# A change to a kernel

A Trainium2 kernel in raw Bass. Each change is traced through the code before it is run; then its result is given, and at the end why.

## The inputs

The reference program's inputs, by name, type and shape:

~~~text
L0_attn_x: float32 [1, 2048, 128]
L0_attn_Wq: float32 [128, 128]
L0_attn_Wk: float32 [128, 128]
L0_attn_Wv: float32 [128, 128]
L0_attn_Wqkv: float32 [384, 128]
L0_attn_bqkv: float32 [384]
L0_attn_Wop: float32 [32, 128]
L0_attn_W2: float32 [1, 32]
L0_attn_b2: float32 [1]
L0_ffn_Wqkv: float32 [6, 128, 3072]
L0_ffn_q_scale: float32 [6, 64]
L0_ffn_k_scale: float32 [6, 64]
L0_ffn_Wo: float32 [6, 1024, 128]
L0_ffn_ln_g: float32 [6, 128]
L0_ffn_ln_b: float32 [6, 128]
L0_ffn_W1: float32 [6, 128, 682]
L0_ffn_b1: float32 [6, 682]
L0_ffn_W2: float32 [6, 341, 128]
L0_ffn_b2: float32 [6, 128]
~~~

## The kernel

This version passes the check below. Parts that the changes do not touch are left out, as marked.

~~~python
from contextlib import ExitStack
import concourse.bass as bass
from concourse import mybir
F32 = mybir.dt.float32
BF16 = mybir.dt.bfloat16
ALU = mybir.AluOpType
ACT = mybir.ActivationFunctionType
AX = mybir.AxisListType.X
P = 128
L = 2048
D = 128
HALF = D // 2
TILES = L // P
DEPTH = 6
HEADS = 16
DH = 64
PAIRS = HEADS // 2
INNER = HEADS * DH
WIN = 32
WINS = P // WIN
SLOTS = 2 * WIN
HID = int(D * 4 * 2 / 3)
HCH = (HID + P - 1) // P
UNITS = DEPTH * TILES
EPS = 1e-5
QK_SCALE = 8.0
NEG = -1e30
LX, LP, LS, LO, LF, LG = 0, 1, 2, 3, 4, 6
ITERS = (UNITS + LG) // 2
FIRST, LAST = LG // 2 + 1, UNITS // 2
GH = 4
GD = D // GH
LEARNED = 32
WINDOWS = (32.0, 64.0, 128.0, 256.0)
BIG = 1e18
class Step:
    def __init__(self, i, j, block, fixed):
        self.i, self.s, self.j, self.base, self.fixed = i, i * 2 + j, j, block * UNITS, fixed
    def on(self, lag):
        return not self.fixed or 0 <= self.s - lag < UNITS
    def unit(self, lag):
        return self.s - lag
    def par(self, lag):
        return (self.j - lag) % 2
    def tile(self, lag):
        return (self.s - lag) % TILES
    def layer(self, lag):
        return (self.s - lag) // TILES
    def count(self, lag, back=0):
        return self.base + (self.s - lag - back + 1)
    def count2(self, lag, back=0):
        return self.i + (self.base // 2 + (self.j - lag - back) // 2 + 1)
def wait(eng, sem, value):
    if isinstance(value, int) and value <= 0:
        return
    eng.wait_ge(sem, value)
def settled(eng, sem):
    eng.wait_ge(sem, 1)
def steps(eng, block, body):
    def both(i, fixed):
        for j in range(2):
            body(Step(i, j, block, fixed))
    for i in range(FIRST):
        both(i, True)
    with eng.Fori(FIRST, LAST) as i:
        both(i, False)
    for i in range(LAST, ITERS):
        both(i, True)
def build(nc, x, fWqkv, fqs, fks, fWo, fg, fb, fW1, fb1, fW2, fb2,
# ... lines 70 to 72 left out
    with ctx:
        def sb(name, shape, dt=F32):
            return ctx.enter_context(nc.sbuf_tensor(name, shape, dt))
        def sem(name):
            return ctx.enter_context(nc.semaphore(name))
        x_res = sb("x_res", [P, TILES, D])
        stream = sb("stream", [P, L + 2])
        rope = sb("rope", [P, TILES, 4 * DH])
        qk_gain = sb("qk_gain", [P, DEPTH, 4 * DH])
        mask = sb("mask", [P, TILES, SLOTS], BF16)
        ident = sb("ident", [P, P])
        ident_b = sb("ident_b", [P, P], BF16)
        decay = sb("decay", [P, 1])
        half_pow = sb("half_pow", [P, TILES])
        ln_g = sb("ln_g", [P, DEPTH])
        ln_b = sb("ln_b", [P, DEPTH])
# ... lines 89 to 97 left out
        ARENA = 28832
        arena = sb("arena", [P, ARENA])
        used = [0]
        def carve(n):
            a = arena[:, used[0]:used[0] + n]
            used[0] += n
            assert used[0] <= ARENA, used[0]
            return a
        v_win = [[carve(2 * PAIRS * DH) for _ in range(WINS)] for _ in range(2)]
        k_bd = carve(PAIRS * 2 * (WIN + P)).rearrange("p (c e t) -> p c e t", c=PAIRS, e=2)
        zeroed = used[0]
        xs = [carve(P) for _ in range(2)]
        xs2 = carve(P)
# ... lines 111 to 116 left out
        q_t = carve(INNER)
# ... lines 118 to 125 left out
        xn = carve(D)
        xn_t = carve(D)
        hb = carve(2 * 2 * HID).rearrange("p (b n) -> p b n", b=2)
        gelu = carve(2 * HID).rearrange("p (b n) -> p b n", b=2)
        hid = carve(2 * HCH * P).rearrange("p (b n) -> p b n", b=2)
        hid_t = carve(HCH * P)
        ss = carve(2 * HEADS)
# ... lines 133 to 137 left out
        mv1 = carve(2)
        rs1 = carve(1)
        ve1 = carve(1)
        used[0] = 0
# ... lines 142 to 168 left out
        def ln_out(n):
            return g_mask if n == 1 else ln_scratch
        A = ctx.enter_context(nc.psum_tensor("ps_a", [P, 1024], F32))
        T = [ctx.enter_context(nc.psum_tensor(f"ps_t{n}", [P, 512], F32)) for n in range(2)]
        S = ctx.enter_context(nc.psum_tensor("ps_s", [P, 1024], F32))
        H = [ctx.enter_context(nc.psum_tensor(f"ps_h{n}", [P, 512], F32)) for n in range(2)]
        def s_bank(k):
            return (A, S)[k // 2 % 2][:, k % 2 * 512:k % 2 * 512 + 512]
        def post_banks(g):
            return (T[0], T[1]) if g % 2 == 0 else (A[:, 0:512], A[:, 512:1024])
# ... lines 179 to 199 left out
        W_DMAS = 5
        STREAM0 = TILES + UNITS
        def stream_count(step, lag):
            return step.base // UNITS * STREAM0 + step.s - lag + 1
        block = ctx.enter_context(nc.Block())
        @block.sync
        def _(sp):
            for t0 in range(0, TILES, 4):
                sp.dma_start(x_res[:, t0:t0 + 4, :],
                             x[0].rearrange("(t p) d -> p t d", p=P)[:, t0:t0 + 4, :]).then_inc(x_in, 16)
            for dst, src in ((ident[:], c_ident), (rope[:], c_rope), (mask_in, c_mask),
                             (decay[:], c_decay), (ln_g[:], fg), (ln_b[:], fb), (b2_col[:], fb2)):
                sp.dma_start(dst, src).then_inc(const_in, 16)
            gain = qk_gain[:].rearrange("p l (a h d) -> p l a h d", a=4, h=2)
            for a, src in ((0, fqs), (2, fks)):
                row = src.rearrange("l (h d) -> l h d", h=2)
                sp.dma_start(qk_gain[:, :, a * DH:(a + 1) * DH], src.partition_broadcast(P)).then_inc(const_in, 16)
                for h in range(2):
                    sp.dma_start(gain[:, :, a + 1, h, :], row[:, 1 - h, :].partition_broadcast(P))\
                      .then_inc(const_in, 16)
            def load_layer(layer):
                par = layer % 2
                lay = bass.ds(layer, 1)
                sp.dma_start(w_qkv[:, bass.ds(par * 3 * INNER, 3 * INNER)],
                             fWqkv[lay].rearrange("a p n -> p (a n)")).then_inc(w_in, 16)
                sp.dma_start(w_o[:, bass.ds(par * PAIRS * D, PAIRS * D)].rearrange("p (c n) -> p c n", c=PAIRS),
                             fWo[lay].rearrange("a (c p) n -> p (a c) n", p=P)).then_inc(w_in, 16)
                sp.dma_start(w_1[:, bass.ds(par * 2 * HID, 2 * HID)],
                             fW1[lay].rearrange("a p n -> p (a n)")).then_inc(w_in, 16)
                sp.dma_start(w_2[:, bass.ds(par * HCH * D, HCH * D)].rearrange("p (c n) -> p c n", c=HCH),
                             fW2[lay].rearrange("a p c n -> p (a c) n")).then_inc(w_in, 16)
                sp.dma_start(b_1[:, bass.ds(par * 2 * HID, 2 * HID)],
                             fb1[lay].rearrange("a n -> (a n)").partition_broadcast(P)).then_inc(w_in, 16)
            def spread_v(blk, unit, par):
                count = blk * UNITS + unit
# ... lines 235 to 287 left out
        def _(pool):
            pool.memset(half_pow[:], -0.5).then_inc(misc_done, 1)
            def layer_norm_rstd(n):
                pool.wait_ge(ln_mv, n + 1)
                pool.tensor_scalar(rstd[:], mv[:, :, 1], EPS, None, ALU.add).then_inc(ln_rstd, 1)
                pool.wait_ge(ln_rstd, 2 * n + 1)
                pool.tensor_tensor(rstd[:], rstd[:], half_pow[:], ALU.pow).then_inc(ln_rstd, 1)
            def body(st):
                if st.on(LX):
                    if st.fixed and st.s == 0:
                        wait(pool, const_in, 16 * (7 + 6))
                    wait(pool, t1_k, st.count(LX, 2))
                    wait(pool, sw_k, st.count(LX, 2))
                    pool.tensor_tensor(table[st.par(LX)], rope[:, bass.ds(st.tile(LX), 1), :].rearrange("p a n -> p (a n)"),
                                       qk_gain[:, bass.ds(st.layer(LX), 1), :].rearrange("p a n -> p (a n)"),
                                       ALU.mult).then_inc(table_ready, 1)
                    pool.wait_ge(stream_ready, stream_count(st, LX))
                    wait(pool, proj_v, st.count(LX, 2))
                    pool.tensor_copy(xs[st.par(LX)], stream[:, bass.ds(st.tile(LX) * P, P)]).then_inc(xs_ready, 1)
                def swap_halves(n, raw_s, sw_s):
                    tab = table[st.par(LP)].rearrange("p (a h d) -> p a h d", a=4, h=2)[:, 2 * n + 1]
                    src = raw[n].rearrange("p (c h d) -> p c h d", h=2, d=DH // 2)
                    dst = swapped.rearrange("p (c h d) -> p c h d", h=2, d=DH // 2)
                    pool.wait_ge(raw_s, st.count(LP))
                    for h in range(2):
                        last = pool.tensor_tensor(dst[:, :, h, :], src[:, :, 1 - h, :],
                                                  tab[:, h:h + 1, :].to_broadcast([P, HEADS, DH // 2]), ALU.mult)
                    last.then_inc(sw_s, 1)
                def add_swapped(n, sw_s, t1_s, add_s):
                    pool.wait_ge(sw_s, st.count(LP))
                    pool.wait_ge(t1_s, st.count(LP))
                    pool.tensor_tensor(rot[n], rot[n], swapped, ALU.add).then_inc(add_s, 1)
                def inverse_norm(n, red_s, mx_s, rn_s):
                    settled(pool, misc_done)
                    pool.wait_ge(red_s, st.count(LP))
                    c = slice(n * HEADS, (n + 1) * HEADS)
                    pool.tensor_scalar(ss[:, c], ss[:, c], 1e-24, None, ALU.max).then_inc(mx_s, 1)
                    pool.wait_ge(mx_s, st.count(LP))
                    pool.tensor_tensor(rn[:, c], ss[:, c], half_pow[:, 0:HEADS], ALU.pow).then_inc(rn_s, 1)
                if st.on(LP):
                    swap_halves(0, raw_q, sw_q)
                if st.on(LP):
                    add_swapped(0, sw_q, t1_q, add_q)
                    inverse_norm(0, red_q, mx_q, rn_q)
                if st.on(LF):
                    pool.wait_ge(attn_res, st.count(LF))
                    wait(pool, f1_ps, st.count(LF, 1))
                    pool.tensor_copy(xs2, stream[:, bass.ds(st.tile(LF) * P, P)]).then_inc(xs2_ready, 1)
                if st.on(LP):
                    swap_halves(1, raw_k, sw_k)
                if st.on(LF):
                    settled(pool, misc_done)
                    pool.wait_ge(mv_done, st.count(LF))
                    pool.tensor_scalar(ve1, mv1[:, 1:2], EPS, None, ALU.add).then_inc(ve_done, 1)
                    pool.wait_ge(ve_done, st.count(LF))
                    pool.tensor_tensor(rs1, ve1, half_pow[:, 0:1], ALU.pow).then_inc(rs_done, 1)
                if st.on(LP):
                    add_swapped(1, sw_k, t1_k, add_k)
                    inverse_norm(1, red_k, mx_k, rn_k)
            pool.wait_ge(misc_done, 1)
            layer_norm_rstd(0)
            steps(pool, 0, body)
            layer_norm_rstd(1)
            layer_norm_rstd(2)
            steps(pool, 1, body)
        @block.vector
        def _(dve):
            def zero_blocks(n):
                dve.memset(arena[:, 0:zeroed], 0.0).then_inc(zero_done, 1)
            def layer_norm(n):
                for t in range(TILES):
                    last = dve.bn_stats(stats[:, t, :], x_res[:, t, :])
                last.then_inc(ln_stats, 1)
                dve.wait_ge(ln_stats, n + 1)
                for t in range(TILES):
                    last = dve.bn_aggr(mv[:, t, :], stats[:, t, :])
# ... lines 364 to 366 left out
                for t in range(TILES):
                    last = dve.tensor_scalar(ln_out(n)[:, t * D:(t + 1) * D], x_res[:, t, :], mv[:, t, 0:1],
                                             rstd[:, t:t + 1], ALU.subtract, ALU.mult)
                last.then_inc(ln_norm, 1)
            def post(n):
                for g in range(4):
                    dve.wait_ge(post_ps, 4 * n + g + 1)
                    for h, bank in enumerate(post_banks(g)):
                        dst = x_res[:, 4 * g:4 * g + 4, h * HALF:(h + 1) * HALF]
                        last = dve.scalar_tensor_tensor(dst, bank[:, 0:4 * HALF].rearrange("p (t d) -> p t d", t=4),
                                                        0.5, dst, ALU.mult, ALU.add)
                    last.then_inc(post_add, 1)
                dve.wait_ge(post_add, 4 * n + 4)
                for par in range(2):
                    dve.wait_ge(v_halo[par], 16 * UNITS * (n + 1))
            def body(st):
                def rotate(n, raw_s, ps_s, sq_s, t1_s, red_s):
                    tab = table[st.par(LP)][:, 2 * n * DH:(2 * n + 1) * DH]
                    dve.wait_ge(raw_s, st.count(LP))
                    dve.wait_ge(table_ready, st.count(LP))
                    wait(dve, ps_s, 2 * st.count(LS))
                    dve.tensor_tensor(rot[n].rearrange("p (h d) -> p h d", d=DH),
                                      raw[n].rearrange("p (h d) -> p h d", d=DH),
                                      tab.unsqueeze(1).to_broadcast([P, HEADS, DH]), ALU.mult).then_inc(t1_s, 1)
                    dve.wait_ge(sq_s, st.count(LP))
                    dve.tensor_reduce(ss[:, n * HEADS:(n + 1) * HEADS], square.rearrange("p (h d) -> p h d", d=DH),
                                      AX, ALU.add).then_inc(red_s, 1)
                def normalise(n, add_s, rn_s, rot_s):
                    dve.wait_ge(add_s, st.count(LP))
                    dve.wait_ge(rn_s, st.count(LP))
                    r = rot[n].rearrange("p (h d) -> p h d", d=DH)
                    dve.tensor_tensor(r, r, rn[:, n * HEADS:(n + 1) * HEADS].unsqueeze(2)
                                      .to_broadcast([P, HEADS, DH]), ALU.mult).then_inc(rot_s, 1)
                if st.on(LP):
                    rotate(0, raw_q, qt_ps, sq_q, t1_q, red_q)
                if st.on(LF):
                    dve.wait_ge(y1t_ps, st.count(LF))
                    t0 = st.tile(LF) * P
                    lo, hi = stream[0:HALF, bass.ds(t0, P)], stream[HALF:P, bass.ds(t0 + 1, P)]
                    dve.tensor_tensor(lo, H[0][0:HALF, 0:P], lo, ALU.add)
                    dve.tensor_tensor(hi, H[0][HALF:P, 0:P], hi, ALU.add).then_inc(attn_res, 1)
                if st.on(LG) and st.j == 0:
                    n = st.base // 2 + (st.s - LG) // 2 + 1
                    dve.wait_ge(gelu_done, n)
                    wait(dve, ht_ps, st.count(LG, 1))
                    dve.tensor_tensor(hid[:, :, 0:HID], hb[:, :, 0:HID], gelu, ALU.mult).then_inc(hid_done, 1)
                if st.on(LO):
                    dve.wait_ge(av_ps, st.count(LO))
                    dve.wait_ge(rsum_done, st.count(LO))
                    dve.tensor_tensor(o_tok.rearrange("p (h d) -> p h d", d=DH),
                                      S[:].rearrange("p (h d) -> p h d", d=DH),
                                      rsum[st.par(LO)].unsqueeze(2).to_broadcast([P, HEADS, DH]), ALU.mult)\
                       .then_inc(o_ready, 1)
                if st.on(LF):
                    dve.wait_ge(f1_ps, st.count(LF))
                    dve.bn_stats(st1, H[0][:, 0:D]).then_inc(bn_done, 1)
                    settled(dve, ln_stats)
                    dve.wait_ge(bn_done, st.count(LF))
                    dve.bn_aggr(mv1, st1).then_inc(mv_done, 1)
                if st.on(LP):
                    rotate(1, raw_k, kt_ps, sq_k, t1_k, red_k)
                if st.on(LF):
                    dve.wait_ge(rs_done, st.count(LF))
                    dve.tensor_scalar(xn, H[0][:, 0:D], mv1[:, 0:1], rs1, ALU.subtract, ALU.mult)\
                       .then_inc(xn_ready, 1)
                if st.on(LP):
                    normalise(0, add_q, rn_q, rot_q)
                if st.on(LS):
                    s3 = S[:].rearrange("p (h k) -> p h k", k=SLOTS)
                    dve.wait_ge(scores_ps, st.count(LS))
                    dve.tensor_reduce(smax, s3, AX, ALU.max).then_inc(max_done, 1)
                    dve.wait_ge(max_done, st.count(LS))
                    wait(dve, pt_ps, 2 * st.count(LO))
                    dve.tensor_tensor(prob.rearrange("p (h k) -> p h k", k=SLOTS), s3,
                                      smax.unsqueeze(2).to_broadcast([P, HEADS, SLOTS]), ALU.subtract)\
                       .then_inc(sub_done, 1)
                    for e in range(2):
                        r = slice(e * DH, (e + 1) * DH)
                        last = dve.tensor_scalar(k_bd[r, :, e, 0:WIN], k_bd[r, :, e, P:P + WIN], decay[r, :], None,
                                                 ALU.mult)
                    last.then_inc(halo, 1)
                if st.on(LG):
                    dve.wait_ge(y2t_ps, st.count(LG))
                    t0 = st.tile(LG) * P
                    lo, hi = stream[0:HALF, bass.ds(t0, P)], stream[HALF:P, bass.ds(t0 + 1, P)]
                    bias = bass.ds(st.layer(LG), 1)
                    dve.scalar_tensor_tensor(lo, H[1][0:HALF, 0:P], b2_col[0:HALF, bias], lo, ALU.add, ALU.add)
                    dve.scalar_tensor_tensor(hi, H[1][HALF:P, 0:P], b2_col[HALF:P, bias], hi, ALU.add, ALU.add)\
                       .then_inc(stream_ready, 1)
                if st.on(LS):
                    dve.wait_ge(exp_done, st.count(LS))
                    dve.tensor_reduce(ssum, prob.rearrange("p (h k) -> p h k", k=SLOTS), AX, ALU.add)\
                       .then_inc(sum_done, 1)
                    dve.wait_ge(sum_done, st.count(LS))
                    dve.reciprocal(rsum[st.par(LS)], ssum).then_inc(rsum_done, 1)
                if st.on(LF):
                    dve.wait_ge(h_ps, st.count(LF))
                    b = st.par(LF)
                    off = (st.layer(LF) % 2) * 2 * HID
                    dve.tensor_tensor(hb[:, b, 0:HID], H[0][:, 0:HID], b_1[:, bass.ds(off, HID)], ALU.add)
                    dve.tensor_tensor(hb[:, b, HID:2 * HID], H[1][:, 0:HID], b_1[:, bass.ds(off + HID, HID)], ALU.add)\
                       .then_inc(hb_done, 1)
                if st.on(LP):
                    normalise(1, add_k, rn_k, rot_k)
            def start(n, blk):
                layer_norm(n)
                if blk == 0:
                    dve.wait_ge(const_in, 16 * (7 + 6))
                    dve.tensor_copy(mask[:], mask_in)
                    dve.tensor_copy(ident_b[:], ident[:]).then_inc(cast_done, 1)
                zero_blocks(blk)
                dve.memset(hid, 0.0)
# ... lines 479 to 483 left out
                last = dve.memset(stream[HALF:P, 0:1], 0.0)
                last.then_inc(stream_ready, TILES)
            dve.wait_ge(x_in, 64)
            start(0, 0)
# ... lines 488 to 491 left out
            for g in range(4):
# ... lines 493 to 495 left out
                dve.tensor_tensor(g_v[:, 4 * g:4 * g + 4, :], H[g % 2][:].rearrange("p (t d) -> p t d", d=D),
                                  g_bv.unsqueeze(1).to_broadcast([P, 4, D]), ALU.add).then_inc(g_v_sb, 1)
            dve.wait_ge(g_zps, 1)
            dve.tensor_scalar(g_dx, H[0][:, 0:TILES], g_b2, None, ALU.add).then_inc(g_zc, 1)
            dve.wait_ge(g_zc, 2)
            dve.tensor_scalar(g_dx, g_dx, 1.0, None, ALU.add).then_inc(g_zc, 1)
            dve.wait_ge(g_zc, 3)
            dve.reciprocal(g_dx, g_dx).then_inc(g_zc, 1)
# ... lines 504 to 509 left out
            def masked_scores(t, h):
                n = t * GH + h
                keys = L - t * P
                dve.tensor_scalar(g_mask[:, 0:keys], g_dist[:, 0:keys], g_thr[:, t, h:h + 1], -BIG,
                                  ALU.is_gt, ALU.mult).then_inc(g_msk, 1)
                dve.wait_ge(g_msk, n + 1)
                if n >= 2:
# ... lines 517 to 530 left out
            def evacuate(n, parity):
                for gidx, w in tgroups[n]:
                    if gidx % 2 == parity:
                        wait(dve, g_ops, n - 1)
                        dve.wait_ge(g_tps, gidx + 1)
                        c = gidx - tgroups[n][0][0]
                        dve.tensor_copy(g_pt[n % 2][:, c * 512:c * 512 + w], T[gidx % 2][:, 0:w]).then_inc(g_tev1, 1)
            def update(t):
                dve.wait_ge(g_ops2, t + 1)
                dve.wait_ge(g_exp, GH * (t + 1))
                b = t % 2
                dve.reciprocal(g_rs[:, GH * b:GH * b + GH], g_sum[:, GH * b:GH * b + GH]).then_inc(g_rsd, 1)
                dve.wait_ge(g_rsd, t + 1)
                for h in range(GH):
                    c = slice(h * GD, (h + 1) * GD)
                    last = dve.scalar_tensor_tensor(x_res[:, t, c], H[1][:, h * GD:(h + 1) * GD],
                                                    g_rs[:, GH * b + h:GH * b + h + 1], x_res[:, t, c],
                                                    ALU.mult, ALU.add)
                last.then_inc(g_upd, 1)
            UN = TILES * GH
# ... lines 551 to 562 left out
        def _(act):
            def body(st):
                if st.on(LO):
                    for n in range(2):
                        act.wait_ge(pt_ps, 2 * st.count(LO) - 1 + n)
                        act.activation(prob_t[:, n * 512:(n + 1) * 512], T[n][:], ACT.Copy).then_inc(pt_sb, 1)
                if st.on(LP):
                    act.wait_ge(proj_q, st.count(LP))
                    wait(act, add_q, st.count(LP, 1))
                    act.activation(raw[0], A[:], ACT.Copy).then_inc(raw_q, 1)
                if st.on(LS):
                    for n in range(2):
                        act.wait_ge(qt_ps, 2 * st.count(LS) - 1 + n)
                        act.activation(q_t[:, n * 512:(n + 1) * 512], T[n][:], ACT.Copy).then_inc(qt_sb, 1)
                if st.on(LP):
                    wait(act, red_k, st.count(LP, 1))
                    act.activation(square, A[:], ACT.Square).then_inc(sq_q, 1)
                if st.on(LG) and st.j == 0:
                    act.wait_ge(hb_done, st.base + st.s - LG + 2)
                    wait(act, hid_done, st.base // 2 + (st.s - LG) // 2)
                    act.activation(gelu, hb[:, :, HID:2 * HID], ACT.Gelu).then_inc(gelu_done, 1)
                if st.on(LS):
                    wait(act, halo, st.count(LS, 1))
                    for n in range(2):
                        act.wait_ge(kt_ps, 2 * st.count(LS) - 1 + n)
                        for e in range(2):
                            r = slice(e * DH, (e + 1) * DH)
                            last = act.activation(k_bd[r, 4 * n:4 * n + 4, e, WIN:WIN + P],
                                                  T[n][r, :].rearrange("p (c t) -> p c t", c=4), ACT.Copy)
                        last.then_inc(kt_sb, 1)
                if st.on(LG):
                    act.wait_ge(ht_ps, st.count(LG))
                    act.activation(hid_t, H[1][:, 0:HCH * P], ACT.Copy).then_inc(ht_sb, 1)
                if st.on(LP):
                    act.wait_ge(proj_k, st.count(LP))
                    wait(act, add_k, st.count(LP, 1))
                    act.activation(raw[1], A[:], ACT.Copy).then_inc(raw_k, 1)
                    act.wait_ge(red_q, st.count(LP))
                    act.activation(square, A[:], ACT.Square).then_inc(sq_k, 1)
                if st.on(LO):
                    for n in range(2):
                        act.wait_ge(ot_ps, 2 * st.count(LO) - 1 + n)
                        act.activation(o_t[:, n * 512:(n + 1) * 512], T[n][:], ACT.Copy).then_inc(ot_sb, 1)
                if st.on(LG):
                    act.wait_ge(y2_ps, st.count(LG))
                    act.activation(y2, H[1][:, 0:D], ACT.Copy).then_inc(y2_sb, 1)
                if st.on(LS):
                    act.wait_ge(sub_done, st.count(LS))
                    act.activation(prob, prob, ACT.Exp).then_inc(exp_done, 1)
                if st.on(LP):
                    act.wait_ge(proj_v, st.count(LP))
                    wait(act, v_dma[st.par(LP)], 8 * 16 * st.count2(LP, 2))
                    wait(act, v_halo[st.par(LP)], 2 * 16 * st.count2(LP, 2))
                    act.activation(v_tok[st.par(LP)].rearrange("p (e c d) -> p c e d", e=2, d=DH),
                                   A[:].rearrange("p (c e d) -> p c e d", e=2, d=DH), ACT.Copy).then_inc(v_ready, 1)
                if st.on(LF):
                    act.wait_ge(xnt_ps, st.count(LF))
                    lay = bass.ds(st.layer(LF), 1)
                    act.activation(xn_t, H[0][:, 0:P], ACT.Identity, bias=ln_b[:, lay], scale=ln_g[:, lay])\
                       .then_inc(xnt_sb, 1)
                if st.on(LO):
                    act.wait_ge(y1_ps, st.count(LO))
                    wait(act, y1t_ps, st.count(LO, 1))
                    act.activation(y1, T[0][:, 0:D], ACT.Copy).then_inc(y1_sb, 1)
            steps(act, 0, body)
            for g in range(4):
                act.wait_ge(ln_ps, 4 + g + 1)
                act.activation(g_xt[:, g * 512:(g + 1) * 512], T[g % 2][:], ACT.Copy).then_inc(ln_lo, 1)
            for g in range(4):
                bank = A[:, (g % 2) * 512:(g % 2) * 512 + 512]
                act.wait_ge(g_qin, g + 1)
                act.activation(g_in[:, g * 512:(g + 1) * 512], bank, ACT.Copy).then_inc(g_qin_sb, 1)
                act.activation(g_relu[:, g * 512:(g + 1) * 512], bank, ACT.Relu).then_inc(g_relu_sb, 1)
            act.wait_ge(g_zero, 1)
# ... lines 637 to 649 left out
            for g in range(4):
                act.wait_ge(g_hps, g + 1)
                act.activation(g_h[0:LEARNED, g * 512:(g + 1) * 512],
                               A[0:LEARNED, (g % 2) * 512:(g % 2) * 512 + 512], ACT.Copy).then_inc(g_hsb, 1)
            act.wait_ge(g_zc, 1)
            act.activation(g_dx, g_dx, ACT.Exp, scale=-1.0).then_inc(g_zc, 1)
            UN = TILES * GH
            for n in range(UN + 3):
# ... lines 658 to 673 left out
                if n >= 6 and (n - 6) % GH == 0:
                    t = (n - 6) // GH
                    act.wait_ge(g_ops, GH * (t + 1))
                    wait(act, g_ops2, t)
                    act.activation(g_ot, H[0][:, 0:P], ACT.Copy).then_inc(g_otsb, 1)
            steps(act, 1, body)
        @block.tensor
        def _(pe):
            def ln_transposes(n):
                pe.wait_ge(ln_norm, n + 1)
                if n == 0:
                    pe.wait_ge(const_in, 16 * (7 + 6))
                for g in range(4):
                    if g >= 2 or n:
                        wait(pe, ln_lo, 4 * n + g - 1)
                    for k in range(4):
                        t = 4 * g + k
                        last = pe.transpose(T[g % 2][:, k * P:(k + 1) * P], ln_out(n)[:, t * D:(t + 1) * D], ident[:])
                    last.then_inc(ln_ps, 1)
            def post(n):
                wait(pe, stream_ready, (n + 1) * STREAM0)
                for g in range(4):
                    if g >= 2 or n:
# ... lines 697 to 705 left out
            def body(st):
                def weights(lag, per):
                    return (st.layer(lag) % 2) * per
                def transposes(dst, src, s, n):
                    for k in range(4):
                        c = 4 * n + k
                        last = pe.transpose(dst[:, k * P:(k + 1) * P], src[:, c * P:(c + 1) * P], ident[:])
                    last.then_inc(s, 1)
                def project(part, sem_out, free, value):
                    wait(pe, free, value)
                    for n in range(2):
                        off = weights(LP, 3 * INNER) + part * INNER + n * 512
                        last = pe.matmul(A[:, n * 512:(n + 1) * 512], xs[st.par(LP)], w_qkv[:, bass.ds(off, 512)],
                                         start=True, stop=True)
                    last.then_inc(sem_out, 1)
# ... lines 721 to 726 left out
                if st.on(LP):
                    pe.wait_ge(xs_ready, st.count(LP))
                    pe.wait_ge(w_in, 16 * W_DMAS * (st.base // UNITS * DEPTH + st.layer(LP) + 1))
                    project(0, proj_q, v_ready, st.count(LP, 1))
                if st.on(LS):
                    pe.wait_ge(rot_q, st.count(LS))
                    for n in range(2):
                        if st.on(LO):
# ... lines 735 to 738 left out
                if st.on(LF):
                    pe.wait_ge(y1_sb, st.count(LF))
                    wait(pe, hb_done, st.count(LF, 1))
                    pe.transpose(H[0][:, 0:P], y1, ident[:]).then_inc(y1t_ps, 1)
                if st.on(LO):
                    pe.wait_ge(v_dma[st.par(LO)], 8 * 16 * st.count2(LO))
# ... lines 745 to 754 left out
                if st.on(LS):
                    pe.wait_ge(rot_k, st.count(LS))
                    for n in range(2):
                        pe.wait_ge(qt_sb, 2 * st.count(LS) - 1 + n)
                        transposes(T[n], rot[1], kt_ps, n)
                if st.on(LF):
                    pe.wait_ge(xs2_ready, st.count(LF))
                    pe.transpose(H[0][:, 0:P], xs2, ident[:]).then_inc(f1_ps, 1)
                if st.on(LP):
                    project(1, proj_k, sq_q, st.count(LP))
                if st.on(LG):
                    if st.j == 0:
                        pe.wait_ge(hid_done, st.base // 2 + (st.s - LG) // 2 + 1)
                    if st.on(LF):
                        wait(pe, hb_done, st.count(LF, 1))
                    else:
                        wait(pe, hb_done, st.base + UNITS)
                        wait(pe, stream_ready, stream_count(st, LG) + TILES - 1)
                    for c in range(HCH):
                        last = pe.transpose(H[1][:, c * P:(c + 1) * P], hid[:, st.par(LG), c * P:(c + 1) * P], ident[:])
                    last.then_inc(ht_ps, 1)
                if st.on(LS):
                    if st.on(LO):
                        pe.wait_ge(o_ready, st.count(LO))
                    for n in range(2):
                        pe.matmul(S[:, n * 512:(n + 1) * 512], ident_b[:],
                                  mask[:, bass.ds(st.tile(LS), 1), :].to_broadcast([P, 8, SLOTS]),
# ... lines 782 to 785 left out
                            for w in range(WINS):
                                last = pe.matmul(S[w * WIN:(w + 1) * WIN, c * P:(c + 1) * P],
                                                 q_t[:, c * P + w * WIN:c * P + (w + 1) * WIN],
                                                 k_bd[:, c, :, w * WIN:w * WIN + SLOTS],
                                                 start=False, stop=True, skip_group_check=True)
                    last.then_inc(scores_ps, 1)
                if st.on(LO):
                    pe.wait_ge(o_ready, st.count(LO))
                    for n in range(2):
                        if st.on(LS):
                            pe.wait_ge(kt_sb, 2 * st.count(LS) - 1 + n)
                        else:
                            pe.wait_ge(pt_sb, 2 * st.count(LO) - 1 + n)
                        transposes(T[n], o_tok, ot_ps, n)
                if st.on(LG):
                    pe.wait_ge(ht_sb, st.count(LG))
                    for c in range(HCH):
                        k = min(P, HID - c * P)
                        off = weights(LG, HCH * D) + c * D
                        last = pe.matmul(H[1][:, 0:D], hid_t[0:k, c * P:(c + 1) * P], w_2[0:k, bass.ds(off, D)],
                                         start=(c == 0), stop=(c == HCH - 1))
                    last.then_inc(y2_ps, 1)
                if st.on(LP):
                    project(2, proj_v, sq_k, st.count(LP))
                if st.on(LF):
                    pe.wait_ge(xn_ready, st.count(LF))
                    pe.transpose(H[0][:, 0:P], xn, ident[:]).then_inc(xnt_ps, 1)
                if st.on(LG):
                    pe.wait_ge(y2_sb, st.count(LG))
                    pe.transpose(H[1][:, 0:P], y2, ident[:]).then_inc(y2t_ps, 1)
                if st.on(LO):
                    for n in range(2):
                        pe.wait_ge(ot_sb, 2 * st.count(LO) - 1 + n)
                        for c in range(4 * n, 4 * n + 4):
                            off = weights(LO, PAIRS * D) + c * D
                            last = pe.matmul(T[0][:, 0:D], o_t[:, c * P:(c + 1) * P],
                                             w_o[:, bass.ds(off, D)], start=(c == 0), stop=(c == PAIRS - 1))
                    last.then_inc(y1_ps, 1)
                if st.on(LF):
                    pe.wait_ge(xnt_sb, st.count(LF))
                    if st.on(LG):
                        pe.wait_ge(stream_ready, stream_count(st, LG) + TILES)
                    for n in range(2):
                        off = weights(LF, 2 * HID) + n * HID
# ... lines 830 to 870 left out
            UN = TILES * GH
            done = [0]
            tdone = [0]
            for n in range(UN + 3):
# ... lines 875 to 885 left out
                if 1 <= n <= UN:
                    m = n - 1
                    pe.wait_ge(g_exp, m + 1)
                    for gidx, w in tgroups[m]:
                        if gidx >= 2:
                            pe.wait_ge(g_tev if gidx % 2 == 0 else g_tev1, gidx // 2)
                        c = gidx - tgroups[m][0][0]
                        for k in range(w // P):
# ... lines 894 to 896 left out
                if 2 <= n <= UN + 1:
# ... lines 898 to 900 left out
                    last_g = tgroups[m][-1][0]
                    pe.wait_ge(g_tev, last_g // 2 + 1 if last_g % 2 == 0 else (last_g + 1) // 2)
                    wait(pe, g_tev1, (last_g + 1) // 2)
                    if h == 0:
# ... lines 905 to 912 left out
                if n >= 6 and (n - 6) % GH == 0:
                    t = (n - 6) // GH
                    pe.wait_ge(g_otsb, t + 1)
                    wait(pe, g_upd, t)
                    pe.transpose(H[1][:, 0:P], g_ot, ident[:]).then_inc(g_ops2, 1)
            ln_transposes(2)
            pe.wait_ge(ln_lo, 12)
            steps(pe, 1, body)
            post(1)
def constants():
# ... lines 923 to 927 left out
    base = (half.astype(np.float64) + 0.4 * DH) / (1.4 * DH)
    power = (np.arange(L) % P - P // 2) / (WIN // 2)
    scale = base[None, :] ** power[:, None]
# ... lines 931 to 934 left out
    decay = np.tile(base ** (P // (WIN // 2)), 4).astype(np.float32)[:, None]
# ... lines 936 to 938 left out
    mask = np.where(seen, 0.0, NEG).astype(np.float32)
# ... lines 940 to 943 left out
def kernel(**inputs):
# ... lines 945 to 961 left out
    args = {k: nc.dram_tensor(k, v.shape, mybir.dt.from_np(v.dtype), kind="ExternalInput").ap()
            for k, v in arrays.items()}
    out = nc.dram_tensor("out", (1, L, D), F32, kind="ExternalOutput").ap()
# ... lines 965 to 968 left out
~~~

## The check

Each version is built for the chip and then run in the instruction-level simulator with its race detector on. The run must end, and the outputs must be finite and agree with the reference within bounds. A version can fail by a data race, a semaphore race, a deadlock, NaN or inf, wrong values, a read of memory that it has not written, or a refusal by the build. The simulator fills memory that was never written with NaN and refuses most reads of bytes that still belong to an earlier tile.

## Change 1, to the kernel above

~~~diff
--- before.py
+++ after.py
@@ -301,9 +301,6 @@
                     pool.tensor_tensor(table[st.par(LX)], rope[:, bass.ds(st.tile(LX), 1), :].rearrange("p a n -> p (a n)"),
                                        qk_gain[:, bass.ds(st.layer(LX), 1), :].rearrange("p a n -> p (a n)"),
                                        ALU.mult).then_inc(table_ready, 1)
-                    pool.wait_ge(stream_ready, stream_count(st, LX))
-                    wait(pool, proj_v, st.count(LX, 2))
-                    pool.tensor_copy(xs[st.par(LX)], stream[:, bass.ds(st.tile(LX) * P, P)]).then_inc(xs_ready, 1)
                 def swap_halves(n, raw_s, sw_s):
                     tab = table[st.par(LP)].rearrange("p (a h d) -> p a h d", a=4, h=2)[:, 2 * n + 1]
                     src = raw[n].rearrange("p (c h d) -> p c h d", h=2, d=DH // 2)
@@ -317,33 +314,23 @@
                     pool.wait_ge(sw_s, st.count(LP))
                     pool.wait_ge(t1_s, st.count(LP))
                     pool.tensor_tensor(rot[n], rot[n], swapped, ALU.add).then_inc(add_s, 1)
-                def inverse_norm(n, red_s, mx_s, rn_s):
-                    settled(pool, misc_done)
-                    pool.wait_ge(red_s, st.count(LP))
+                def inverse_norm(n, mx_s, rn_s):
+                    pool.wait_ge(mx_s, st.count(LP))
                     c = slice(n * HEADS, (n + 1) * HEADS)
-                    pool.tensor_scalar(ss[:, c], ss[:, c], 1e-24, None, ALU.max).then_inc(mx_s, 1)
-                    pool.wait_ge(mx_s, st.count(LP))
                     pool.tensor_tensor(rn[:, c], ss[:, c], half_pow[:, 0:HEADS], ALU.pow).then_inc(rn_s, 1)
                 if st.on(LP):
                     swap_halves(0, raw_q, sw_q)
                 if st.on(LP):
                     add_swapped(0, sw_q, t1_q, add_q)
-                    inverse_norm(0, red_q, mx_q, rn_q)
+                    inverse_norm(0, mx_q, rn_q)
                 if st.on(LF):
-                    pool.wait_ge(attn_res, st.count(LF))
-                    wait(pool, f1_ps, st.count(LF, 1))
-                    pool.tensor_copy(xs2, stream[:, bass.ds(st.tile(LF) * P, P)]).then_inc(xs2_ready, 1)
-                if st.on(LP):
-                    swap_halves(1, raw_k, sw_k)
-                if st.on(LF):
-                    settled(pool, misc_done)
-                    pool.wait_ge(mv_done, st.count(LF))
-                    pool.tensor_scalar(ve1, mv1[:, 1:2], EPS, None, ALU.add).then_inc(ve_done, 1)
                     pool.wait_ge(ve_done, st.count(LF))
                     pool.tensor_tensor(rs1, ve1, half_pow[:, 0:1], ALU.pow).then_inc(rs_done, 1)
                 if st.on(LP):
+                    swap_halves(1, raw_k, sw_k)
+                if st.on(LP):
                     add_swapped(1, sw_k, t1_k, add_k)
-                    inverse_norm(1, red_k, mx_k, rn_k)
+                    inverse_norm(1, mx_k, rn_k)
             pool.wait_ge(misc_done, 1)
             layer_norm_rstd(0)
             steps(pool, 0, body)
@@ -380,7 +367,7 @@
                 for par in range(2):
                     dve.wait_ge(v_halo[par], 16 * UNITS * (n + 1))
             def body(st):
-                def rotate(n, raw_s, ps_s, sq_s, t1_s, red_s):
+                def rotate(n, raw_s, ps_s, sq_s, t1_s, red_s, mx_s):
                     tab = table[st.par(LP)][:, 2 * n * DH:(2 * n + 1) * DH]
                     dve.wait_ge(raw_s, st.count(LP))
                     dve.wait_ge(table_ready, st.count(LP))
@@ -391,25 +378,26 @@
                     dve.wait_ge(sq_s, st.count(LP))
                     dve.tensor_reduce(ss[:, n * HEADS:(n + 1) * HEADS], square.rearrange("p (h d) -> p h d", d=DH),
                                       AX, ALU.add).then_inc(red_s, 1)
+                    dve.wait_ge(red_s, st.count(LP))
+                    c = slice(n * HEADS, (n + 1) * HEADS)
+                    dve.tensor_scalar(ss[:, c], ss[:, c], 1e-24, None, ALU.max).then_inc(mx_s, 1)
                 def normalise(n, add_s, rn_s, rot_s):
                     dve.wait_ge(add_s, st.count(LP))
                     dve.wait_ge(rn_s, st.count(LP))
                     r = rot[n].rearrange("p (h d) -> p h d", d=DH)
                     dve.tensor_tensor(r, r, rn[:, n * HEADS:(n + 1) * HEADS].unsqueeze(2)
                                       .to_broadcast([P, HEADS, DH]), ALU.mult).then_inc(rot_s, 1)
-                if st.on(LP):
-                    rotate(0, raw_q, qt_ps, sq_q, t1_q, red_q)
                 if st.on(LF):
                     dve.wait_ge(y1t_ps, st.count(LF))
                     t0 = st.tile(LF) * P
                     lo, hi = stream[0:HALF, bass.ds(t0, P)], stream[HALF:P, bass.ds(t0 + 1, P)]
                     dve.tensor_tensor(lo, H[0][0:HALF, 0:P], lo, ALU.add)
                     dve.tensor_tensor(hi, H[0][HALF:P, 0:P], hi, ALU.add).then_inc(attn_res, 1)
-                if st.on(LG) and st.j == 0:
-                    n = st.base // 2 + (st.s - LG) // 2 + 1
-                    dve.wait_ge(gelu_done, n)
-                    wait(dve, ht_ps, st.count(LG, 1))
-                    dve.tensor_tensor(hid[:, :, 0:HID], hb[:, :, 0:HID], gelu, ALU.mult).then_inc(hid_done, 1)
+                    settled(dve, ln_stats)
+                    dve.wait_ge(attn_res, st.count(LF))
+                    dve.tensor_copy(xs2, stream[:, bass.ds(t0, P)]).then_inc(xs2_ready, 1)
+                if st.on(LP):
+                    rotate(0, raw_q, qt_ps, sq_q, t1_q, red_q, mx_q)
                 if st.on(LO):
                     dve.wait_ge(av_ps, st.count(LO))
                     dve.wait_ge(rsum_done, st.count(LO))
@@ -423,14 +411,20 @@
                     settled(dve, ln_stats)
                     dve.wait_ge(bn_done, st.count(LF))
                     dve.bn_aggr(mv1, st1).then_inc(mv_done, 1)
-                if st.on(LP):
-                    rotate(1, raw_k, kt_ps, sq_k, t1_k, red_k)
+                    dve.wait_ge(mv_done, st.count(LF))
+                    wait(dve, rs_done, st.count(LF, 1))
+                    dve.tensor_scalar(ve1, mv1[:, 1:2], EPS, None, ALU.add).then_inc(ve_done, 1)
                 if st.on(LF):
                     dve.wait_ge(rs_done, st.count(LF))
                     dve.tensor_scalar(xn, H[0][:, 0:D], mv1[:, 0:1], rs1, ALU.subtract, ALU.mult)\
                        .then_inc(xn_ready, 1)
-                if st.on(LP):
-                    normalise(0, add_q, rn_q, rot_q)
+                if st.on(LG) and st.j == 0:
+                    n = st.base // 2 + (st.s - LG) // 2 + 1
+                    dve.wait_ge(gelu_done, n)
+                    wait(dve, ht_ps, st.count(LG, 1))
+                    dve.tensor_tensor(hid[:, :, 0:HID], hb[:, :, 0:HID], gelu, ALU.mult).then_inc(hid_done, 1)
+                if st.on(LP):
+                    rotate(1, raw_k, kt_ps, sq_k, t1_k, red_k, mx_k)
                 if st.on(LS):
                     s3 = S[:].rearrange("p (h k) -> p h k", k=SLOTS)
                     dve.wait_ge(scores_ps, st.count(LS))
@@ -453,6 +447,14 @@
                     dve.scalar_tensor_tensor(lo, H[1][0:HALF, 0:P], b2_col[0:HALF, bias], lo, ALU.add, ALU.add)
                     dve.scalar_tensor_tensor(hi, H[1][HALF:P, 0:P], b2_col[HALF:P, bias], hi, ALU.add, ALU.add)\
                        .then_inc(stream_ready, 1)
+                if st.on(LX):
+                    settled(dve, ln_stats)
+                    wait(dve, proj_v, st.count(LX, 2))
+                    settled(dve, ln_stats)
+                    dve.wait_ge(stream_ready, stream_count(st, LX))
+                    dve.tensor_copy(xs[st.par(LX)], stream[:, bass.ds(st.tile(LX) * P, P)]).then_inc(xs_ready, 1)
+                if st.on(LP):
+                    normalise(0, add_q, rn_q, rot_q)
                 if st.on(LS):
                     dve.wait_ge(exp_done, st.count(LS))
                     dve.tensor_reduce(ssum, prob.rearrange("p (h k) -> p h k", k=SLOTS), AX, ALU.add)\
@@ -577,10 +579,6 @@
                 if st.on(LP):
                     wait(act, red_k, st.count(LP, 1))
                     act.activation(square, A[:], ACT.Square).then_inc(sq_q, 1)
-                if st.on(LG) and st.j == 0:
-                    act.wait_ge(hb_done, st.base + st.s - LG + 2)
-                    wait(act, hid_done, st.base // 2 + (st.s - LG) // 2)
-                    act.activation(gelu, hb[:, :, HID:2 * HID], ACT.Gelu).then_inc(gelu_done, 1)
                 if st.on(LS):
                     wait(act, halo, st.count(LS, 1))
                     for n in range(2):
@@ -590,15 +588,24 @@
                             last = act.activation(k_bd[r, 4 * n:4 * n + 4, e, WIN:WIN + P],
                                                   T[n][r, :].rearrange("p (c t) -> p c t", c=4), ACT.Copy)
                         last.then_inc(kt_sb, 1)
-                if st.on(LG):
-                    act.wait_ge(ht_ps, st.count(LG))
-                    act.activation(hid_t, H[1][:, 0:HCH * P], ACT.Copy).then_inc(ht_sb, 1)
+                if st.on(LG) and st.j == 0:
+                    act.wait_ge(hb_done, st.base + st.s - LG + 2)
+                    wait(act, hid_done, st.base // 2 + (st.s - LG) // 2)
+                    act.activation(gelu, hb[:, :, HID:2 * HID], ACT.Gelu).then_inc(gelu_done, 1)
                 if st.on(LP):
                     act.wait_ge(proj_k, st.count(LP))
                     wait(act, add_k, st.count(LP, 1))
                     act.activation(raw[1], A[:], ACT.Copy).then_inc(raw_k, 1)
                     act.wait_ge(red_q, st.count(LP))
                     act.activation(square, A[:], ACT.Square).then_inc(sq_k, 1)
+                if st.on(LF):
+                    act.wait_ge(xnt_ps, st.count(LF))
+                    lay = bass.ds(st.layer(LF), 1)
+                    act.activation(xn_t, H[0][:, 0:P], ACT.Identity, bias=ln_b[:, lay], scale=ln_g[:, lay])\
+                       .then_inc(xnt_sb, 1)
+                if st.on(LG):
+                    act.wait_ge(ht_ps, st.count(LG))
+                    act.activation(hid_t, H[1][:, 0:HCH * P], ACT.Copy).then_inc(ht_sb, 1)
                 if st.on(LO):
                     for n in range(2):
                         act.wait_ge(ot_ps, 2 * st.count(LO) - 1 + n)
@@ -615,11 +622,6 @@
                     wait(act, v_halo[st.par(LP)], 2 * 16 * st.count2(LP, 2))
                     act.activation(v_tok[st.par(LP)].rearrange("p (e c d) -> p c e d", e=2, d=DH),
                                    A[:].rearrange("p (c e d) -> p c e d", e=2, d=DH), ACT.Copy).then_inc(v_ready, 1)
-                if st.on(LF):
-                    act.wait_ge(xnt_ps, st.count(LF))
-                    lay = bass.ds(st.layer(LF), 1)
-                    act.activation(xn_t, H[0][:, 0:P], ACT.Identity, bias=ln_b[:, lay], scale=ln_g[:, lay])\
-                       .then_inc(xnt_sb, 1)
                 if st.on(LO):
                     act.wait_ge(y1_ps, st.count(LO))
                     wait(act, y1t_ps, st.count(LO, 1))
@@ -762,6 +764,25 @@
                     pe.transpose(H[0][:, 0:P], xs2, ident[:]).then_inc(f1_ps, 1)
                 if st.on(LP):
                     project(1, proj_k, sq_q, st.count(LP))
+                if st.on(LS):
+                    if st.on(LO):
+                        pe.wait_ge(o_ready, st.count(LO))
+                    for n in range(2):
+                        pe.matmul(S[:, n * 512:(n + 1) * 512], ident_b[:],
+                                  mask[:, bass.ds(st.tile(LS), 1), :].to_broadcast([P, 8, SLOTS]),
+                                  start=True, stop=True)
+                    for n in range(2):
+                        pe.wait_ge(kt_sb, 2 * st.count(LS) - 1 + n)
+                        for c in range(4 * n, 4 * n + 4):
+                            for w in range(WINS):
+                                last = pe.matmul(S[w * WIN:(w + 1) * WIN, c * P:(c + 1) * P],
+                                                 q_t[:, c * P + w * WIN:c * P + (w + 1) * WIN],
+                                                 k_bd[:, c, :, w * WIN:w * WIN + SLOTS],
+                                                 start=False, stop=True, skip_group_check=True)
+                    last.then_inc(scores_ps, 1)
+                if st.on(LF):
+                    pe.wait_ge(xn_ready, st.count(LF))
+                    pe.transpose(H[0][:, 0:P], xn, ident[:]).then_inc(xnt_ps, 1)
                 if st.on(LG):
                     if st.j == 0:
                         pe.wait_ge(hid_done, st.base // 2 + (st.s - LG) // 2 + 1)
@@ -773,22 +794,6 @@
                     for c in range(HCH):
                         last = pe.transpose(H[1][:, c * P:(c + 1) * P], hid[:, st.par(LG), c * P:(c + 1) * P], ident[:])
                     last.then_inc(ht_ps, 1)
-                if st.on(LS):
-                    if st.on(LO):
-                        pe.wait_ge(o_ready, st.count(LO))
-                    for n in range(2):
-                        pe.matmul(S[:, n * 512:(n + 1) * 512], ident_b[:],
-                                  mask[:, bass.ds(st.tile(LS), 1), :].to_broadcast([P, 8, SLOTS]),
-                                  start=True, stop=True)
-                    for n in range(2):
-                        pe.wait_ge(kt_sb, 2 * st.count(LS) - 1 + n)
-                        for c in range(4 * n, 4 * n + 4):
-                            for w in range(WINS):
-                                last = pe.matmul(S[w * WIN:(w + 1) * WIN, c * P:(c + 1) * P],
-                                                 q_t[:, c * P + w * WIN:c * P + (w + 1) * WIN],
-                                                 k_bd[:, c, :, w * WIN:w * WIN + SLOTS],
-                                                 start=False, stop=True, skip_group_check=True)
-                    last.then_inc(scores_ps, 1)
                 if st.on(LO):
                     pe.wait_ge(o_ready, st.count(LO))
                     for n in range(2):
@@ -807,9 +812,6 @@
                     last.then_inc(y2_ps, 1)
                 if st.on(LP):
                     project(2, proj_v, sq_k, st.count(LP))
-                if st.on(LF):
-                    pe.wait_ge(xn_ready, st.count(LF))
-                    pe.transpose(H[0][:, 0:P], xn, ident[:]).then_inc(xnt_ps, 1)
                 if st.on(LG):
                     pe.wait_ge(y2_sb, st.count(LG))
                     pe.transpose(H[1][:, 0:P], y2, ident[:]).then_inc(y2t_ps, 1)
~~~

### Trace

1. Hunks in diff order.
 - Pool loses the `xs` copy with its waits on `stream_ready` and `proj_v`; the `table` write stays.
 - Pool `inverse_norm` loses the max on `ss` and its `red_s` wait; the power now waits on `mx_s`. Pool loses the `xs2` copy (`attn_res`, `f1_ps`) and the `ve1` add (`mv_done`). `swap_halves(1)` goes after the `rs1` power.
 - DVE `rotate` gains the max on `ss` (`mx_q`, `mx_k`). Its order becomes: LF stream add and `xs2`, `rotate(0)`, `o_tok`, bn and `ve1`, `xn`, `hid`, `rotate(1)`, softmax and halo, LG stream add, `xs`, `normalise(0)`, sums, `hb`, `normalise(1)`.
 - ACT: gelu after the `k_bd` copy; `xn_t` then `hid_t` after `sq_k`.
 - PE: scores (S) and the `xn` transpose (H[0]) now precede the `hid` transposes (H[1]).

2. `xs` on DVE. Does it overwrite what PE reads? It waits `proj_v >= st.count(LX, 2)`. At step 2 that is 1, at step 50 it is 49, at step 95 it is 94. `project(2, proj_v, ...)` of unit s-2 ends the use of that parity, and it runs in step s-1, so the wait is reachable and sufficient. PE reads the new slot in step s+1 after `xs_ready >= st.count(LP)`. At step 0 DVE reaches `xs` with only `st.on(LX)` true, so `xs_ready` becomes 1 for step 1.

3. Is the data in `stream` right for `xs`? At step 50 the wait is `stream_ready >= 51`: 16 from the start plus 35 LG updates, so unit 34, the same tile one layer earlier, is complete. Step 50's LG adds to unit 44 and its LF to unit 46, which are other tiles. The shifted half reaches only one column into tiles 13 and 15, while `xs` reads tile 2. LF first changes unit 50's columns in step 53, where unit 49's shifted half reaches one column into tile 2, later on the same engine. In step 0 the wait is for 1 and the start gave 16. In block 1 the base 112 is `STREAM0 = 16 + 96`, consistent.

4. `xs2` on DVE: the read follows `hi` with only `settled` and `dve.wait_ge(attn_res, st.count(LF))` between. The increment sits on the second add. The Trainium skill (VectorE: DVE perf modes) warns that the drain does not make a same-engine read-after-write safe and that a semaphore does; here one is waited, and the queue is strict FIFO, so the earlier `lo` add lies behind it too. The removed `f1_ps` wait for the previous unit is replaced by `dve.wait_ge(f1_ps, st.count(LF))`, which DVE passed before `bn_stats` one step earlier. PE overwrites H[0] with f1 only after `xs2_ready`, hence after both adds read H[0].

5. `ss`: reduce increments `red_s`, DVE waits it, then max increments `mx_s`, which Pool awaits. Can the next reduce overwrite `ss` while Pool still reads? `normalise(0)` waits `rn_q` in step s before `rotate(0)` in s+1; `normalise(1)` waits `rn_k` in the same way. ACT reuses `square` on `red_q` and `red_k`, whose increments remain. Pool's next `rn` write follows an `mx_s` that DVE issues after the former `normalise`. Those orders are closed.

6. `ve1`, `rs1`, `mv1`: `bn_aggr`, wait `mv_done`, wait previous `rs_done`, then the add with `ve_done`. Pool's power waits `ve_done`. Pool's next `rs1` write waits a `ve_done` that comes after the previous `xn` in the DVE queue. `half_pow` was written by Pool, and `pool.wait_ge(misc_done, 1)` before the first use still orders it after the `settled` calls go. The add and max with immediates over SBUF are legal on DVE.

7. Does the new order form a cycle? Take step 50.
 - PE projects q on last step's `xs` and `v_ready`, and transposes `rot[0]` on last step's `rot_q`. ACT copies T, `raw[0]` and `q_t` without anything new from DVE.
 - PE does y1t on last step's `y1_sb` and `hb_done`; DVE then adds and makes `xs2`, then `rotate(0)`, needing `raw_q` and `sq_q`. ACT's square needs last step's `red_k`.
 - PE av gives `av_ps`, DVE `o_tok`. PE kt, then f1 on `xs2_ready`; DVE bn and `ve1`. Pool has passed `t1_q` and `mx_q`, so it serves `rs_done`. DVE `xn`.
 - PE projects k after `sq_q`, runs scores after `kt_sb`, which ACT gives before gelu, then xnt after `xn_ready`.

8. Second half of the step. ACT gelu waits `hb_done` 46 (0+50-6+2): unit 45 from step 49. DVE `hid` follows, then PE ht. ACT `raw[1]`, `sq_k`, `xn_t`, `hid_t` match PE's proj_k, xnt, ht. DVE `rotate(1)` needs `raw_k`, `sq_k`. PE ot, y2, proj_v, y2t need `ot` from `o_ready` and `kt_sb`, `ht_sb`, `sq_k`, `y2_sb`; DVE softmax needs scores only. DVE's LG add follows y2t, then PE h passes `stream_ready`. Pool's later `swap_halves(1)` precedes `t1_k` and `mx_k` waits already served, so `normalise(1)` ends the step. No cycle in this walk.

9. Banks. Can the earlier scores hit S while `o_tok` reads it? `pe.wait_ge(o_ready, st.count(LO))` moved with the block. Earlier xnt writes H[0] after `xn_ready`, which is behind `bn_stats` and `xn`. ht writes H[1] after last step's `hb_done`, which sits behind last step's LG read in the DVE queue. h writes H[0] after `xnt_sb` and H[1] after the current LG `stream_ready`. `xn_t` is overwritten only after `xnt_ps`, which PE reaches after last step's h matmuls, and matmuls complete in program order. The same argument serves `hid_t` through `ht_ps`.

10. Ends. At step 100 LF is off: ht waits `hb_done` 96 and `stream_ready` 95+15 = 110, that is 94 updates, met after step 99. At step 6 `hid` waits gelu 1, whose `hb_done` 2 came in step 5; `ht_ps` count 0 is skipped.

11. Removed Pool waits at block starts. Without the `stream_ready` wait of step 0, Pool may write `table[1]` earlier, held only by `t1_k` and `sw_k` (96 in block 1). Does that meet other users of the arena? In the earlier version `table[0]` was already written before the `stream_ready` wait. In block 1 Pool must first pass `layer_norm_rstd(2)`, behind DVE's `ln_mv` 3. Where `table`, `ln_scratch` and `mask_in` lie is left out (111 to 116, 118 to 125), so an overlap with `table[1]` alone cannot be tested; no printed line shows one.

12. Weighing. Every removed wait has a replacement by DVE queue order or by a moved wait, and the reordered queues agree. The riskiest new access is the `xs2` read of freshly added `stream`, closed by `dve.wait_ge(attn_res, st.count(LF))`. The residual doubt is the early `table[1]` write. The forecast is that the version passes.

Verdict before the run: it passes the check (chance of passing: 82 in 100).

### Result

The version failed with a data race.

~~~text
RaceCondition: Single-core race (core 0)
READ(arena) without proper synchronization with prior op WRITE(arena) which is Pool instruction #9, but this READ is only synchronized with Pool instructions through #8.
Prior Instruction I-691 :  PL TensorTensor wait:S[const_in]>=208 out=[dt.float32@arena_set+11136:[[28832, 128], [1, 256]]] in=[dt.float32@rope_set:[[4096, 128], [1, 256]], dt.float32@qk_gain_set:[[1536, 128], [1, 256]]] op=AluOpType.mult  update:S[table_ready]++1
Current Instruction I-694 :  PL TensorTensor wait:S[raw_q]>=1 out=[dt.float32@arena_set+14720:[[28832, 128], [64, 16], [1, 32]]] in=[dt.float32@arena_set+11680:[[28832, 128], [64, 16], [1, 32]], dt.float32@arena_set+11200:[[28832, 128], [0, 16], [1, 32]]] op=AluOpType.mult 
~~~

## Trying a fix

The message puts the fault inside Pool. The prior write I-691, Pool instruction #9 at arena 11136, is `table[0]` in step 0. The read I-694 of step 1 is `swap_halves(0)`, whose 11200 is 64 columns into that table; `raw_q>=1` covers Pool only through #8. Before the change, Pool's `xs` copy followed the table write, so `xs_ready`, `proj_q` and `raw_q` led back past it. The change gave that copy to DVE, which waits for no current table there, so the path is gone. Queue order alone does not secure the read. It needs a wait on `table_ready` for unit s-1. Inside `swap_halves` one line serves both calls, including `swap_halves(1)`, and both parities; a DVE wait before `xs` would tie the copy to an unrelated table.

~~~diff
--- before.py
+++ after.py
@@ -306,4 +306,5 @@
                     src = raw[n].rearrange("p (c h d) -> p c h d", h=2, d=DH // 2)
                     dst = swapped.rearrange("p (c h d) -> p c h d", h=2, d=DH // 2)
+                    pool.wait_ge(table_ready, st.count(LP))
                     pool.wait_ge(raw_s, st.count(LP))
                     for h in range(2):
~~~

In step s Pool has already issued the writes for units s-1 and s, so waiting for `st.count(LP)`, which is s in block 0, is reachable and covers the table read. The uncounted increment of unit s follows the counted one in Pool's queue, as for the same wait in `rotate`. No new buffer or cycle appears. The remaining risk is a fault hidden behind this one, chiefly in the moved DVE copies or left-out lines; their printed waits look closed. Chance of passing: 88 in 100.

The patched version failed with a data race.

~~~text
RaceCondition: Single-core race (core 0)
WRITE(arena) without proper synchronization with prior op READ(arena) which is Pool instruction #13, but this WRITE is only synchronized with Pool instructions through #12.
Prior Instruction I-699 :  PL TensorTensor wait:S[t1_q]>=1 out=[dt.float32@arena_set+15744:[[28832, 128], [1, 1024]]] in=[dt.float32@arena_set+15744:[[28832, 128], [1, 1024]], dt.float32@arena_set+14720:[[28832, 128], [1, 1024]]] op=AluOpType.add  update:S[add_q]++1
Current Instruction I-704 :  PL TensorTensor wait:S[raw_k]>=1 out=[dt.float32@arena_set+14720:[[28832, 128], [64, 16], [1, 32]]] in=[dt.float32@arena_set+12704:[[28832, 128], [64, 16], [1, 32]], dt.float32@arena_set+11328:[[28832, 128], [0, 16], [1, 32]]] op=AluOpType.mult 
~~~

### A second try, on top of the first

The first fault is gone: the run passed the `table[0]` read and shows a second fault that it hid. The prior I-699, Pool instruction #13, is `add_swapped(0)`, which reads `swapped` at 14720 while it updates `rot[0]` at 15744. The current I-704 is `swap_halves(1)`, which writes 14720 with Pool secured only through #12. Before the change, `inverse_norm` ran the max on Pool after that add and waited `mx_q`, so Pool had waited past the add. Now `mx_q` comes from DVE, and `raw_k` does not cover the add. The `mx_k` wait after `add_swapped(1)` was lost alike, leaving the next step's `swap_halves(0)` open. A repair must wait for the add before `swapped` is rewritten. A wait on `add_s` at the end of `add_swapped` closes both places.

~~~diff
--- before.py
+++ after.py
@@ -316,4 +316,5 @@
                     pool.wait_ge(t1_s, st.count(LP))
                     pool.tensor_tensor(rot[n], rot[n], swapped, ALU.add).then_inc(add_s, 1)
+                    pool.wait_ge(add_s, st.count(LP))
                 def inverse_norm(n, mx_s, rn_s):
                     pool.wait_ge(mx_s, st.count(LP))
~~~

Each add raises its own semaphore to exactly `st.count(LP)` just before the wait, so the wait ends and no later increment can precede it. It orders the read of `swapped` before the next write within the step and across steps. The moved DVE work was recounted for the same slip: `xs`, `xs2`, `ss`, `st1`, `mv1` and `ve1` are each covered by `proj_v`, `f1_ps`, `rn_s`, `mv_done` or `rs_done`. The remaining risk lies in left-out lines. Chance of passing: 88 in 100.

The patched version passed the check.

The pass confirms that the two waits together clear both messages. The first alone did not pass, the second was not run alone, and the patched version was not run on a chip. The first try said that Pool has issued the writes for units s-1 and s in every step s; in step 96 there is no unit 96 to write, but the wait for 96 is met by unit 95's write of step 95. The patch cures the missing order and keeps the whole change. The wait at the end of `add_swapped` also holds back the powers on `rn` and `rs1`, which do not touch `swapped`; a wait on the preceding add just before each `swap_halves` would order the same two places without holding them. The forecast of the first try looked to "the moved DVE copies", but the second fault lay within Pool.

## Why change 1 failed

Two rules decide the case, and both come from the checker's messages: before a Pool read of bytes that Pool wrote earlier, a wait or an explicit drain must prove that the write completed, and before a Pool write over bytes that Pool read earlier, a wait or an explicit drain must prove that the read completed. The proof may come directly or through other engines. Queue order does not count as either.

Before the change both orders came as by-products of Pool's own increments. The `xs_ready` increment behind the table write protected `table`, and the `mx_s` increment behind each `add_swapped` protected `swapped`.

The instructions cover 128 partitions from the same start, so each core reads and rewrites only what it handled itself. The Trainium skill (GPSIMD Engine Reference) asks for a wait where a different core wrote, and says a core starts the next instruction once its share is finished. The messages ask for more than the page does. It is therefore likely, but not shown by any run, that only the checker objects to these two places and that the waits serve only to satisfy it.

The trace in hindsight. Step 2 quoted the `xs_ready` wait and followed it only for `xs`. It did not ask what else Pool's increment had proved. Step 12's "Every removed wait has a replacement" counted waits, not increments that changed engine. The printed `swap_halves` has `pool.wait_ge(raw_s, st.count(LP))` and reads `table`, while `table_ready` is awaited only on DVE; that showed the gap.

Step 5 checked `ss` and `rn` when `mx_s` moved, but said "Those orders are closed" without visiting `swapped`. `add_swapped(0)` reads it and `swap_halves(1)` rewrites it, and `raw_k` in step 1 does not follow from `add_q`. The same holds from `add_swapped(1)` to the next step's `swap_halves(0)`. The patched version waits for both adds.

Step 11 looked at `table[1]` for an overlap in unseen lines, when the printed read of `table[0]` was the failing one. The values recounted in steps 2, 3, 8, 10 and 11 hold.

To carry over. When an instruction with its increment leaves an engine's queue, list the earlier writes and reads of that engine whose completion the increment also proved. Then look for another wait or an explicit drain, direct or through other engines, before each later read or write of the written bytes and before each later write of the read bytes, on whatever engine it runs (two matmuls or transposes of one row tile on PE need neither between them).
